# A change to a kernel

A Trainium2 kernel in raw Bass. Each change is traced through the code before it is run; then its result is given, and at the end why.

## The inputs

From the reference program:

~~~python
kernel_name = 'mk_gnn_resnorm_d4_gnn_r64_f66bf6'
~~~

The reference program's inputs, by name, type and shape:

~~~text
x: float32 [100000, 64]
src: int32 [25000]
dst: int32 [25000]
edge_attr_3: float32 [25000, 3]
L0_gnn_Wd1: float32 [3, 64]
L0_gnn_bd1: float32 [64]
L0_gnn_g1: float32 [64]
L0_gnn_b1: float32 [64]
L0_gnn_Wd2: float32 [64, 64]
L0_gnn_bd2: float32 [64]
L0_gnn_g2: float32 [64]
L0_gnn_b2: float32 [64]
L0_gnn_W1: float32 [64, 64]
L0_gnn_W2: float32 [64, 64]
L0_gnn_W3: float32 [64, 64]
L1_gnn_W_l: float32 [64, 64]
L1_gnn_W_r: float32 [64, 64]
L1_gnn_b: float32 [64]
L1_gnn_gamma: float32 [64]
L1_gnn_beta: float32 [64]
L2_gnn_W: float32 [1, 128]
L2_gnn_b: float32 [1]
L3_gnn_W1: float32 [128, 64]
L3_gnn_b1: float32 [128]
L3_gnn_W2: float32 [128, 128]
L3_gnn_b2: float32 [128]
L3_gnn_W3: float32 [64, 128]
L3_gnn_b3: float32 [64]
~~~

## The kernel

This version passes the check below. Parts that the changes do not touch are left out, as marked.

~~~python
import math
import concourse.bass as bass
from concourse import mybir
from contextlib import ExitStack
F32 = mybir.dt.float32
I32 = mybir.dt.int32
BF16 = mybir.dt.bfloat16
F16 = mybir.dt.float16
U8 = mybir.dt.uint8
ALU = mybir.AluOpType
ACT = mybir.ActivationFunctionType
AX = mybir.AxisListType.X
N = 100000
E = 25000
C = 64
H = 128
P = 128
CT = 4
CE = CT * P
ITERS = -(-E // (2 * CE))
EP = ITERS * 2 * CE
NT = EP // P
ST = 10
NODE_ROWS = 8
DN = P * NODE_ROWS
D_FULL = N // DN
D_REST = (N - D_FULL * DN) // NODE_ROWS
D_ITERS = D_FULL // 2
BLOCKS_G1, BLOCKS_OU = 21, 47
# ... lines 30 to 35 stand in the diff
EPS = 1e-5
BIG = 1e30
GELU = "gelu_and_others"
LN_EXP = "natural_log_exp_and_others"
class Plan:
    def __init__(self, nc, ctx):
        self.nc, self.ctx = nc, ctx
    def sb(self, name, shape, dt=F32):
        return self.ctx.enter_context(self.nc.sbuf_tensor(name, shape, dt))
    def dram(self, name, shape, dt=F32):
        return self.nc.dram_tensor(name, shape, dt, kind="Internal").ap()
class Stage:
# ... lines 48 to 53 left out
    def sb(self, name, shape, dt=F32):
        return self.ctx.enter_context(self.nc.sbuf_tensor(f"{self.name}_{name}", shape, dt))
    def ps(self, name, shape, dt=F32):
        return self.ctx.enter_context(self.nc.psum_tensor(f"{self.name}_{name}", shape, dt))
    def sem(self, name):
        s = self.nc.alloc_semaphore(f"{self.name}_{name}")
        self.sems.append(s)
        return s
    def pair(self, name):
        return [self.sem(f"{name}0"), self.sem(f"{name}1")]
# ... lines 64 to 69 left out
def groups(ap, n):
    return ap.rearrange("p (n f) -> p n f", n=n)
def over(ap, f):
    return ap.unsqueeze(2).to_broadcast([ap.shape[0], ap.shape[1], f])
def row(ap, n):
    return ap.rearrange("(a n) -> a n", a=1)
def build(nc, a, out):
    ctx = ExitStack()
    with ctx:
        k = Plan(nc, ctx)
        k.ident = k.sb("ident", [P, P])
        k.ones = k.sb("ones", [P, H])
        k.same = k.sb("same", [P, EP + 4], U8)
        k.last = k.sb("last", [P, NT])
        k.src = k.sb("src", [P, NT], I32)
        k.dst = k.sb("dst", [P, NT], I32)
# ... lines 86 to 94 left out
        k.center = k.sb("center", [P, P])
# ... lines 96 to 116 left out
        k.gram = k.sb("gram", [P, P + 1])
# ... lines 118 to 121 left out
        k.t1 = k.dram("t1", (2 * EP, C)); k.d1 = k.t1
# ... lines 123 to 143 left out
def by_chunk(ap):
    return ap.rearrange("(i t p) f -> i p t f", t=CT, p=P)
def one(ap, i):
    v = ap[bass.ds(i, 1)]
    return v.rearrange("a p t f -> (a p) t f")
def index_stage(nc, k, a):
    Q = NT // 2
    with Stage(nc, "ix") as g:
        ends = g.sb("ends", [Q, 6, 2 * P], I32)
# ... lines 153 to 171 left out
        zeros = g.sem("zeros"); made = g.sem("made")
        dstp = a["dstp"]
        with nc.Block() as block:
# ... lines 175 to 224 left out
            def _(pool):
                gp = nc.gpsimd
# ... lines 227 to 274 left out
            def _(dve):
# ... lines 276 to 292 left out
                v.tensor_copy(endf[:, 4, :], ends[:, 4, :])
                v.tensor_tensor(fore[:, :], ends[:, 4, :], ends[:, 5, :], ALU.not_equal)
# ... lines 295 to 317 left out
                for n in range(2):
                    i = v.tensor_copy(crow[:, n, 0:Q], pr[n][:, :])
                i.then_inc(dsteps, 1)
                dve.wait_ge(dsteps, 2)
                v.tensor_tensor_scan(crow[:, 2, 1:Q + 1], crow[:, 1, 0:Q], crow[:, 0, 0:Q], 0.0, ALU.mult, ALU.add)\
# ... lines 323 to 364 left out
                v.memset(k.center[:, :], 0.0)
                v.memset(k.halves[:, :], 0.0).then_inc(made, 1)
                dve.wait_ge(made, 1)
                for h in range(2):
                    v.memset(k.halves[C * h:C * h + C, h:h + 1], 1.0)
                    v.tensor_scalar(k.center[C * h:C * h + C, C * h:C * h + C],
                                    k.ident[C * h:C * h + C, C * h:C * h + C], -1.0 / C, None, ALU.add)
def reuse(eng, sem, value):
    if not (isinstance(value, int) and value == 0):
        eng.wait_ge(sem, value)
def last_of(j, b):
    return 2 * j + (b + 1)
# ... lines 377 to 395 stand in the diff
        pool.sem_inc(self.passed, 1)
        for t in range(CT):
            for h in range(2):
# ... lines 399 to 406 stand in the diff
    with Stage(nc, "mg") as g:
        pair = lambda name, shape, dt=F32: [g.sb(f"{name}{b}", shape, dt) for b in range(2)]
        attr = g.sb("attr", [P, QUARTER * CE])
        turned_w = g.sb("turned_w", [C, 100])
        inner, mean4 = g.sb("inner", [100, 100]), g.sb("mean4", [100, 100])
# ... lines 412 to 428 left out
        names = ("wide_blank", "wide_in", "ones_in", "attr_in", "blank", "summed_w", "centered_w", "w_turned", "w_flat", "w_inner", "blocks",
                 "inner_in", "product", "prod", "var", "clamped", "ln", "rstd", "scaled0",
                 "first", "gelu1", "second", "added", "sq", "sumsq", "var_ln", "dev", "scaled", "turned", "gelu2",
                 "numbered", "ranks_in", "sides", "values", "equal", "ranked", "own_f", "found_in", "place_in",
                 "same_in", "zero_in", "pos_in")
        e = {n: g.sem(n) for n in names}
        y_in = [g.sem(f"y_in{n}") for n in range(4)]
        with nc.Block() as block:
            @block.gpsimd
            def _(pool):
                gp = nc.gpsimd
                gp.iota(rank_i[:, :], pattern=[[0, 1]], base=1, channel_multiplier=1).then_inc(e["numbered"], 1)
# ... lines 441 to 450 stand in the diff
                    if u >= 4:
                        sp.wait_ge(e["equal"], u - 3)
                    sp.dma_start(y[u % 4][:, :], row(k.wanted[u * CE:(u + 1) * CE], CE).to_broadcast([P, CE]))\
                        .then_inc(y_in[u % 4], 16)
                sp.wait_ge(e["ones_in"], 1)
# ... lines 456 to 469 left out
            def _(pe):
                t = nc.tensor
                def first(j, hf):
                    m = 2 * j + hf
                    reuse(pe, e["gelu1"], max(0, m - 1))
                    for b in range(2):
                        h, at = divmod(2 * j + b, QUARTER)
                        i = t.matmul(pt[hf][C * b:C * b + C, 0:HALF], wide[:, h, :],
                                     attr[0:100, at * CE + hf * HALF:at * CE + hf * HALF + HALF], start=True, stop=True)
                    i.then_inc(e["first"], 1)
                def second(j, hf):
                    m = 2 * j + hf
                    pe.wait_ge(e["gelu1"], m + 1)
                    reuse(pe, e["added"], max(0, m - 1))
# ... lines 484 to 486 left out
                    i.then_inc(e["second"], 1)
# ... lines 488 to 495 left out
                def ranks(u):
                    pe.wait_ge(e["equal"], u + 1)
                    for n in range(CT):
                        cols = slice(n * P, n * P + P)
                        at = u * CT + n
                        t.matmul(prn[:, at, 0:1], E_[u % 2][:, cols], rank[:, :], start=False, stop=False,
                                 skip_group_check=True)
                        for h in range(2):
                            i = t.matmul(prn[:, at, 1:2], sg[u % 3][h][:, cols], one16[:, :], start=False, stop=False,
# ... lines 505 to 606 left out
            def _(dve):
                v = nc.vector
                def center_weights():
                    parts = [(k.wd1[32 * n:32 * n + 4, :], 32 * n, 4) for n in range(4)] + \
                        [(k.wd2[C * h:C * h + C, C * h:C * h + C], C * h, C) for h in range(2)]
                    for w, first, rows in parts:
                        at = rowsum[first:first + rows, 0:1] if rows == 4 else rowsum[first:first + rows, 1:2]
# ... lines 614 to 617 left out
                    for w, first, rows in parts:
                        at = rowsum[first:first + rows, 0:1] if rows == 4 else rowsum[first:first + rows, 1:2]
# ... lines 620 to 631 left out
                def sums(j):
                    for hf in range(2):
                        m = 2 * j + hf
                        dve.wait_ge(e["sq"], m + 1)
                        v.tensor_reduce(out=q[:, m * CT:(m + 1) * CT], in_=groups(zq[hf][:, :], CT), op=ALU.add,
                                        axis=AX).then_inc(e["sumsq"], 1)
# ... lines 638 to 652 left out
                for n in range(4):
                    at = slice(32 * n, 32 * n + 4)
                    v.memset(mean4[at, at], 1.0 / C).then_inc(e["inner_in"], 1)
                dve.wait_ge(e["w_inner"], 1)
                for n in range(4):
                    at = slice(32 * n, 32 * n + 4)
                    v.tensor_copy(inner[at, at], pz[1][at, at]).then_inc(e["inner_in"], 1)
                dve.wait_ge(e["attr_in"], 64)
                for c in range(QUARTER + 2):
# ... lines 662 to 666 left out
                    if c >= 2:
                        at = attr[0:100, (c - 2) * CE:(c - 1) * CE]
# ... lines 669 to 708 left out
class NodeLane:
    def __init__(self, nc, g, k, x, first, count):
        self.nc, self.k, self.x, self.first, self.count = nc, k, x, first, count
        F = NODE_ROWS * C
        self.X = [[g.sb(f"nx{w}{b}", [P, F]) for b in range(2)] for w in range(2)]
        self.Z = [g.sb(f"nz{b}", [P, NODE_ROWS // 2 * (P + 1)]) for b in range(2)]
        self.Q = [g.sb(f"nq{b}", [P, F]) for b in range(2)]
        self.ZT = [g.sb(f"nzt{b}", [P, F]) for b in range(2)]
        self.st = [g.sb(f"nst{b}", [P, 3, NODE_ROWS]) for b in range(2)]
# ... lines 718 to 752 left out
    def dve_center(self, dve, i, w):
        v, d, G = self.nc.vector, self.d, NODE_ROWS
        for b in range(2):
            p = self.parts(i, b)
            dve.wait_ge(self.x_in[w][b], 8 * i + (8 if w else 16))
            v.tensor_reduce(out=self.st[b][0:p, 0, :], in_=groups(self.X[w][b][0:p, :], G), op=ALU.add, axis=AX)\
                .then_inc(d["sum"], 1)
        for b in range(2):
            p = self.parts(i, b)
            dve.wait_ge(d["sum"], last_of(i, b))
            v.scalar_tensor_tensor(groups(self.X[w][b][0:p, :], G), over(self.st[b][0:p, 0, :], C), -1.0 / C,
                                   groups(self.X[w][b][0:p, :], G), ALU.mult, ALU.add).then_inc(d["cen"], 1)
    def act_square(self, act, i, w):
        d = self.d
        for b in range(2):
            p = self.parts(i, b)
            act.wait_ge(d["cen"], last_of(i, b))
            reuse(act, d["sumsq"], 2 * i)
            self.nc.scalar.activation(self.Q[b][0:p, :], self.X[w][b][0:p, :], ACT.Square).then_inc(d["sq"], 1)
    def dve_sumsq(self, dve, i):
        d = self.d
        for b in range(2):
            p = self.parts(i, b)
            dve.wait_ge(d["sq"], last_of(i, b))
            self.nc.vector.tensor_reduce(out=self.st[b][0:p, 1, :], in_=groups(self.Q[b][0:p, :], NODE_ROWS),
                                         op=ALU.add, axis=AX).then_inc(d["sumsq"], 1)
    def act_dev(self, act, i):
        s, d = self.nc.scalar, self.d
        for b in range(2):
            p = self.parts(i, b)
            act.wait_ge(d["sumsq"], last_of(i, b))
            s.activation(self.st[b][0:p, 1, :], self.st[b][0:p, 1, :], ACT.Ln, scale=1.0 / C, bias=self.k.eps[0:p, 0:1])\
                .then_inc(d["ln"], 1)
        for b in range(2):
            p = self.parts(i, b)
            act.wait_ge(d["ln"], last_of(i, b))
            s.activation(self.st[b][0:p, 2, :], self.st[b][0:p, 1, :], ACT.Exp, scale=-0.5).then_inc(d["dev"], 1)
    def dve_norm(self, dve, i, w):
        d = self.d
        for b in range(2):
            p = self.parts(i, b)
            dve.wait_ge(d["dev"], last_of(i, b))
            if not isinstance(i, int) or i >= 1:
                dve.wait_ge(d["gram"], last_of(i, b) - 2)
                dve.wait_ge(self.x1_out[b], 16 * i)
            self.nc.vector.tensor_tensor(
# ... lines 799 to 801 left out
                .to_broadcast([p, NODE_ROWS // 2, 2, C]), ALU.mult).then_inc(d["norm"], 1)
    def pe_turn(self, pe, i, b):
        d, p = self.d, self.parts(i, b)
        pe.wait_ge(d["norm"], last_of(i, b))
        if p == P:
            reuse(pe, d["flat"], 2 * i + b)
            for n in range(NODE_ROWS // 2):
                s = self.nc.tensor.transpose(self.pXT[:, n * P:n * P + P], self.Z[b][:, n * (P + 1):n * (P + 1) + P],
                                             self.k.ident[:, :])
            s.then_inc(d["turned"], 1)
    def pe_gram(self, pe, i, b, pG):
        p = self.parts(i, b)
        for n in range(NODE_ROWS // 2):
            rows = self.Z[b][0:p, n * (P + 1):(n + 1) * (P + 1)]
            s = self.nc.tensor.matmul(pG, rows[:, 0:P], rows, start=False, stop=False, skip_group_check=True)
        s.then_inc(self.d["gram"], 1)
    def act_flat(self, act, i, b):
        d = self.d
        if self.parts(i, b) == P:
            act.wait_ge(d["turned"], last_of(i, b))
            if not isinstance(i, int) or i >= 1:
                act.wait_ge(self.turned_out[b], 16 * i)
            self.nc.scalar.activation(self.ZT[b][:, :], self.pXT[:, :], ACT.Copy).then_inc(d["flat"], 1)
def attention_stage(nc, k, a):
    with Stage(nc, "at") as g:
        pairs = lambda name, shape, dt=F32: [g.sb(f"{name}{b}", shape, dt) for b in range(2)]
        both = lambda name, shape, dt=F32: [pairs(f"{name}{w}", shape, dt) for w in range(2)]
        early = k.early
        W, got = early.W, early.got
        twice = g.sb("twice", [P, P])
        upper = g.sb("upper", [P, P])
        XF = pairs("XF", [P, CE])
        anew = pairs("anew", [P, CE])
        L = pairs("L", [P, CE])
        M = pairs("M", [P, CE + 1])
        A = pairs("A", [P, CE])
        S = pairs("S", [P, CE])
        Y = both("Y", [P, 2 * CT * C])
        N1 = pairs("N1", [P, 2 * CT * C])
        Q = pairs("Q", [P, 2 * CT * C])
# ... lines 842 to 848 stand in the diff
        zero = g.sb("zero", [1, 2 * (P + 1)])
        pA = [g.ps(f"pA{b}", [P, CE]) for b in range(2)]
        pL = [g.ps(f"pL{b}", [P, CE]) for b in range(2)]
        pV = [g.ps(f"pV{b}", [P, CE]) for b in range(2)]
        pG = g.ps("pG", [P, 2, P + 1])
# ... lines 854 to 861 stand in the diff
            return per // 2 * q + (per // 2 if w else per)
        with nc.Block() as block:
            @block.gpsimd
            def _(pool):
# ... lines 866 to 884 stand in the diff
                def edges(q, r):
                    if q is not None:
                        for b in range(2):
                            sp.wait_ge(e["norm"], last_of(q, b))
                            sp.dma_start(one(by_chunk(k.t1), 2 * q + (b + 2 * ITERS)), ends(N1[b])[:, :, 0, :]).then_inc(s1_out[b], 16)
                    if r is not None:
                        for b in range(2):
                            sp.wait_ge(e["znorm"], last_of(r, b))
                            sp.dma_start(one(by_chunk(k.d1), 2 * r + b), groups(Z[b][:, :], CT)).then_inc(d1_out[b], 16)
                def step(q, r, w, more=True):
                    if q is not None and more:
                        lane.sp_load(sp, q + 1, 1 - w)
                    if r is not None:
# ... lines 898 to 905 left out
                with sp.Fori(0, ITERS // 2 - 2) as j:
# ... lines 907 to 911 left out
                for b in range(2):
                    sp.wait_ge(s1_out[b], 16 * ITERS)
# ... lines 914 to 916 left out
            def _(pe):
                t = nc.tensor
                def step(q, r, w):
                    if q is not None:
                        for b in range(2):
                            pe.wait_ge(got[w][b], seen(q, w, 32 * CT))
# ... lines 923 to 929 stand in the diff
                        for b in range(2):
                            pe.wait_ge(e["ends"], last_of(q, b))
# ... lines 932 to 937 stand in the diff
                        for b in range(2):
                            t.matmul(pL[b][:, :], twice[rows[b], :], z[rows[b], :], start=False, stop=True,
                                     skip_group_check=True)
                        for b in range(2):
                            t.matmul(pV[b][:, :], upper[rows[b], :], z[rows[b], :], start=False, stop=True,
                                     skip_group_check=True).then_inc(e["products"], 1)
# ... lines 944 to 958 stand in the diff
                            i.then_inc(e["gram"], 1)
                        lane.pe_turn(pe, r, 1)
                        lane.pe_gram(pe, r, 1, pG[:, 1, :])
                pe.wait_ge(e["starts"], 10)
                pe.wait_ge(ones_z, 2)
# ... lines 964 to 968 left out
            def _(act):
                s = nc.scalar
                s.preload_act_table_set(LN_EXP)
                def step(q, r, w):
                    first = [] if q is None else range(2)
                    second = [] if r is None else range(2)
                    for b in first:
                        act.wait_ge(e["turned"], last_of(q, b))
                        s.activation(XF[b][:, :], pA[b][:, :], ACT.Copy).then_inc(e["ends"], 1)
                    for b in first:
                        reuse(act, e["maxed"], 2 * q)
# ... lines 980 to 988 stand in the diff
                        act.wait_ge(e["sumsq"], last_of(q, b))
                        s.activation(st[b][:, 1, :], st[b][:, 1, :], ACT.Ln, scale=1.0 / C, bias=k.eps[:, 0:1])\
                            .then_inc(e["ln"], 1)
                    for b in first:
                        act.wait_ge(e["ln"], last_of(q, b))
                        s.activation(st[b][:, 2, :], st[b][:, 1, :], ACT.Exp, scale=-0.5).then_inc(e["dev"], 1)
                    for b in second:
                        act.wait_ge(e["back"], last_of(r, b))
                        reuse(act, e["ratio"], 2 * r)
                        s.activation(groups(D[b][:, :], CT), ends(pA[b])[:, :, 0, :], ACT.Ln).then_inc(e["lnsum"], 1)
                    for b in second:
# ... lines 1000 to 1005 left out
                    for b in first:
                        act.wait_ge(e["diffs"], last_of(q, b))
                        s.activation(L[b][:, :], A[b][:, :], ACT.Relu).then_inc(e["bent"], 1)
                        s.activation(A[b][:, :], A[b][:, :], ACT.Relu, scale=-1.0).then_inc(e["bent"], 1)
                    for b in second:
                        act.wait_ge(e["zcen"], last_of(r, b))
                        reuse(act, e["zsumsq"], 2 * r)
                        s.activation(R[b][:, :], Z[b][:, :], ACT.Square).then_inc(e["zsq"], 1)
                    for b in first:
                        act.wait_ge(e["bent"], 4 * q + (2 * b + 2))
                        s.activation(A[b][:, :], A[b][:, :], ACT.Exp, scale=-1.0).then_inc(e["decay"], 1)
                    for b in second:
# ... lines 1018 to 1020 left out
                    for b in second:
                        act.wait_ge(e["zln"], last_of(r, b))
                        s.activation(zt[b][:, 2, :], zt[b][:, 1, :], ACT.Exp, scale=-0.5).then_inc(e["zdev"], 1)
                    for b in first:
                        s.activation(L[b][:, :], L[b][:, :], ACT.Exp, scale=-1.0).then_inc(e["weights"], 1)
# ... lines 1026 to 1029 left out
            def _(dve):
# ... lines 1031 to 1046 left out
                def step(q, r, w):
                    first = [] if q is None else range(2)
                    second = [] if r is None else range(2)
                    for b in second:
                        dve.wait_ge(e["weights"], last_of(r, b))
                        v.tensor_tensor(L[b][high, :], L[b][high, :], pV[b][high, :], ALU.mult)\
                            .then_inc(e["weighed"], 1)
                    for b in second:
                        dve.wait_ge(e["weighed"], last_of(r, b))
# ... lines 1056 to 1076 stand in the diff
                            .then_inc(e["sumsq"], 1)
                    if r is not None:
                        lane.dve_norm(dve, r, 1 - w)
                    for b in first:
                        dve.wait_ge(e["products"], last_of(q, b))
                        v.tensor_copy(M[b][:, 0:1], M[1 - b][:, CE:CE + 1])
                        dve.wait_ge(e["anew"], last_of(q, b))
                        v.tensor_tensor_scan(M[b][:, 1:CE + 1], pL[b][:, :], anew[b][:, :], M[1 - b][:, CE:CE + 1],
                                             ALU.max, ALU.add).then_inc(e["maxed"], 1)
                        dve.wait_ge(e["maxed"], last_of(q, b))
                    for b in first:
                        v.tensor_tensor(A[b][:, :], M[b][:, 0:CE], pL[b][:, :], ALU.subtract)\
                            .then_inc(e["diffs"], 1)
                    if q is not None:
                        lane.dve_sumsq(dve, q)
                    for b in second:
                        dve.wait_ge(e["sums"], last_of(r, b))
                        reuse(dve, d1_out[b], 16 * r)
                        v.tensor_tensor(groups(Z[b][:, :], CT), ends(pA[b])[:, :, 1, :], groups(D[b][:, :], CT),
                                        ALU.mult).then_inc(e["ratio"], 1)
                    for b in second:
                        dve.wait_ge(e["ratio"], last_of(r, b))
                        v.tensor_tensor(groups(Z[b][:, :], CT), groups(Z[b][:, :], CT), ends(Y[1 - w][b])[:, :, 1, :],
                                        ALU.add).then_inc(e["added"], 1)
                    for b in second:
                        dve.wait_ge(e["added"], last_of(r, b))
                        v.tensor_reduce(out=zt[b][:, 0, :], in_=groups(Z[b][:, :], CT), op=ALU.add, axis=AX)\
                            .then_inc(e["zsum"], 1)
                    for b in second:
                        dve.wait_ge(e["zsum"], last_of(r, b))
                        v.scalar_tensor_tensor(groups(Z[b][:, :], CT), over(zt[b][:, 0, :], C), -1.0 / C,
                                               groups(Z[b][:, :], CT), ALU.mult, ALU.add).then_inc(e["zcen"], 1)
                    for b in second:
                        dve.wait_ge(e["zsq"], last_of(r, b))
                        v.tensor_reduce(out=zt[b][:, 1, :], in_=groups(R[b][:, :], CT), op=ALU.add, axis=AX)\
# ... lines 1112 to 1118 stand in the diff
                        dve.wait_ge(e["zdev"], last_of(r, b))
                        v.tensor_tensor(groups(Z[b][:, :], CT), groups(Z[b][:, :], CT), over(zt[b][:, 2, :], C),
                                        ALU.mult).then_inc(e["znorm"], 1)
                by_step(dve, step)
                dve.wait_ge(e["gram"], 2 * ITERS)
                dve.wait_ge(lane.d["gram"], 2 * ITERS)
                v.memset(k.gram[:, :], 0.0).then_inc(lowered, 1)
                v.tensor_copy(lower[:, :, :], pG[C:P, :, :]).then_inc(lowered, 1)
                dve.wait_ge(lowered, 2)
                for at, from_ in ((slice(0, C), slice(C, P)), (slice(P, P + 1), slice(P, P + 1))):
                    g0 = k.gram[0:C, at]
                    v.tensor_tensor(g0, pG[0:C, 1, at], lower[:, 1, from_], ALU.add).then_inc(lowered, 1)
                dve.wait_ge(lowered, 4)
                for at in (slice(0, C), slice(P, P + 1)):
                    v.tensor_tensor(k.gram[0:C, at], k.gram[0:C, at], pG[0:C, 0, at], ALU.subtract).then_inc(lowered, 1)
                dve.wait_ge(lowered, 6)
                for at, from_ in ((slice(0, C), slice(C, P)), (slice(P, P + 1), slice(P, P + 1))):
                    v.tensor_tensor(k.gram[0:C, at], k.gram[0:C, at], lower[:, 0, from_], ALU.subtract)\
                        .then_inc(lowered, 1)
def by_step(eng, step):
    assert ITERS % 2 == 1
# ... lines 1140 to 1142 left out
    with eng.Fori(0, ITERS // 2 - 1) as j:
# ... lines 1144 to 1152 left out
def by_ring(eng, step):
    assert ITERS % 2 == 1
    for q in range(3):
        step(q, q % 2)
    with eng.Fori(0, ITERS // 2 - 1) as j:
        step(2 * j + 3, 1)
        step(2 * j + 4, 0)
def by_two(eng, step):
    step(0, 0)
    step(1, 1)
    with eng.Fori(0, ITERS // 2 - 1) as j:
# ... lines 1164 to 1166 left out
def again(q):
    return not isinstance(q, int) or q >= 2
def stage_columns(nc, cols, w, columns, staged, q):
    nc.gpsimd.tensor_copy(cols[w][:, :], columns[:, bass.ds(2 * CT * q, 2 * CT)]).then_inc(staged, 1)
def gather_rows(nc, pool, cols, passed, table, slot, turned, got, bound, q, w, b):
    if not isinstance(q, int) or q >= 2:
        pool.wait_ge(turned, 2 * q + (b - 3))
    pool.sem_inc(passed, 1)
    for t in range(CT):
        c = b * CT + t
        nc.gpsimd.indirect_dma_start(out=slot(w, b, t), out_offset=None, in_=table,
                                     in_offset=bass.IndirectOffsetOnAxis(ap=cols[w][:, c:c + 1], axis=0),
                                     bounds_check=bound, oob_is_err=False).then_inc(got[w][b], 16)
def gather_loop(nc, pool, k, cols, staged, passed, table, slot, turned, got, bound):
    def step(q, w, more=True):
        pool.wait_ge(staged, q + 1)
        gather_rows(nc, pool, cols, passed, table, slot, turned, got, bound, q, w, 0)
        if more:
            if not isinstance(q, int) or q >= 1:
                for b in range(2):
                    pool.wait_ge(got[1 - w][b], ring_count(q - 1, 1 - w, 16 * CT))
            stage_columns(nc, cols, 1 - w, k.pos, staged, q + 1)
        gather_rows(nc, pool, cols, passed, table, slot, turned, got, bound, q, w, 1)
    stage_columns(nc, cols, 0, k.pos, staged, 0)
    for q in range(3):
        step(q, q % 2)
    with pool.Fori(0, ITERS // 2 - 2) as j:
# ... lines 1194 to 1197 left out
def dense_rows(ap, c):
    first = N - DN if isinstance(c, int) and c == D_FULL else c * DN
    return ap[bass.ds(first, DN)].rearrange("(p n) f -> p (n f)", n=NODE_ROWS)
def one_block(ap, c):
    return ap[bass.ds(c, 1)].rearrange("a p f -> (a p) f")
class DenseLane:
    def __init__(self, nc, g, k, n):
        G, F = NODE_ROWS, NODE_ROWS * C
        self.nc, self.k = nc, k
        sb = lambda name, shape: g.sb(f"{name}{n}", shape)
        self.X = [sb(f"X{w}_", [P, F]) for w in range(2)]
        self.X3 = [sb(f"X3{w}_", [P, F]) for w in range(2)]
        self.XF = [sb(f"XF{w}_", [P, F]) for w in range(2)]
        self.U, self.Q, self.T, self.R, self.UF, self.E, self.O, self.ZF = (
            sb(name, [P, F]) for name in ("U", "Q", "T", "R", "UF", "E", "O", "ZF"))
        self.Q4, self.Y = sb("Q4", [P, F]), sb("Y", [P, F])
        self.H1, self.H2 = sb("H1", [P, 2, F]), sb("H2", [P, 2, F])
        self.st = sb("st", [P, 8, G])
# ... lines 1216 to 1286 left out
        e, st, s = self.e, self.st, self.nc.scalar
# ... lines 1288 to 1291 left out
        e, st, s = self.e, self.st, self.nc.scalar
# ... lines 1293 to 1317 left out
        e, st, s = self.e, self.st, self.nc.scalar
# ... lines 1319 to 1323 left out
        e, st, s = self.e, self.st, self.nc.scalar
# ... lines 1325 to 1434 left out
        e, st, s = self.e, self.st, self.nc.scalar
# ... lines 1436 to 1439 left out
        e, st, s = self.e, self.st, self.nc.scalar
# ... lines 1441 to 1448 left out
class LaneOrder:
    def __init__(self, lane, first, count):
        self.lane, self.first, self.count = lane, first, count
    def of(self, q):
        return tuple(q - d if 0 <= q - d < self.count else None for d in range(3))
    def run(self, eng, step):
        last = self.count - 2 + self.count % 2
# ... lines 1456 to 1479 left out
class LateOrder(LaneOrder):
    def run_late(self, eng, step, late):
        last = 2 * ITERS
# ... lines 1483 to 1510 left out
def override_rows(nc, pool, k, table, width, idx, landing, sems, trips, bound):
    gp = nc.gpsimd
    with pool.Fori(0, trips) as j:
        for b in range(2):
            pool.wait_ge(sems["copied"][b], 16 * j)
            gp.tensor_copy(idx[b][:, :], k.pos[:, bass.ds((2 * j + b) * CT, CT)]).then_inc(sems["staged"], 1)
        for b in range(2):
            pool.wait_ge(sems["staged"], last_of(j, b))
            pool.wait_ge(sems["landed"][b], 16 * j + 16)
            pool.sem_inc(sems["passed"], 1)
            for t in range(CT):
                gp.indirect_dma_start(out=landing[b][:, t * width:(t + 1) * width], out_offset=None, in_=table,
                                      in_offset=bass.IndirectOffsetOnAxis(ap=idx[b][:, t:t + 1], axis=0),
                                      bounds_check=bound, oob_is_err=False).then_inc(sems["got"][b], 16)
def ends(t):
    return t[:, :].rearrange("p (t w c) -> p t w c", t=CT, w=2)
def mean_stage(nc, k, a):
    with Stage(nc, "me") as g:
        pairs = lambda name, shape, dt=F32: [g.sb(f"{name}{b}", shape, dt) for b in range(2)]
        both = lambda name, shape, dt=F32: [pairs(f"{name}{w}", shape, dt) for w in range(2)]
        W = both("W", [P, CT * C])
        X = both("X", [P, CE])
        S = pairs("S", [C, CE])
        XM = pairs("XM", [P, CT * (P + 1)])
        pA = [g.ps(f"pA{b}", [C, CE]) for b in range(2)]
# ... lines 1536 to 1539 left out
        first = ITERS
        count = NODE_PAIRS - first
        lane = NodeLane(nc, g, k, a["x"], first, count)
        got, d1_in, agg_out = ([g.pair(f"{n}{w}_") for w in range(2)] for n in ("got", "d1_in", "agg_out"))
# ... lines 1544 to 1558 left out
        with nc.Block() as block:
            @block.gpsimd
            def _(pool):
                bound = pool.to_reg(2 * EP - 1)
# ... lines 1563 to 1640 left out
            def _(dve):
# ... lines 1642 to 1649 left out
                def step(q, r, w):
# ... lines 1651 to 1654 left out
                    for b in range(2):
                        at = bass.ds((2 * q + b) * CE, CE)
# ... lines 1657 to 1751 left out
def update_stage(nc, k):
    Q2 = NT // 2
    G = 2 * CT
    with Stage(nc, "up") as g:
        pairs = lambda name, shape, dt=F32: [g.sb(f"{name}{b}", shape, dt) for b in range(2)]
        both = lambda name, shape, dt=F32: [pairs(f"{name}{w}", shape, dt) for w in range(2)]
        X = [pairs(f"X{w}_", [P, CE]) for w in range(4)]
        R = [pairs(f"R{w}_", [P, CT * C]) for w in range(4)]
        XF = pairs("XF", [P, 6 * P])
        U = both("U", [P, G * C])
        Q = pairs("Q", [P, G * C])
# ... lines 1763 to 1767 left out
        st = pairs("st", [P, 5, G])
# ... lines 1769 to 1776 left out
        Y = both("Y", [P, G * C])
# ... lines 1778 to 1798 left out
        with nc.Block() as block:
# ... lines 1800 to 1890 left out
            def _(act):
# ... lines 1892 to 1917 left out
                def dev(r, b):
# ... lines 1919 to 1947 left out
            def _(dve):
# ... lines 1949 to 1972 left out
                def norm(r, x, b):
# ... lines 1974 to 2035 left out
def attention2_stage(nc, k):
    Q2 = NT // 2
    G = 2 * CT
    with Stage(nc, "a2") as g:
# ... lines 2040 to 2048 left out
        st = g.sb("st", [P, 2, G])
# ... lines 2050 to 2058 left out
        pA = [g.ps(f"pA{b}", [P, CE]) for b in range(2)]
# ... lines 2060 to 2064 left out
        with nc.Block() as block:
# ... lines 2066 to 2089 left out
            def _(pe):
# ... lines 2091 to 2121 left out
                def back(q, w):
# ... lines 2123 to 2274 left out
def gcn1_stage(nc, k, out):
    with Stage(nc, "g1") as g:
        pairs = lambda name, shape, dt=F32: [g.sb(f"{name}{b}", shape, dt) for b in range(2)]
        both = lambda name, shape, dt=F32: [pairs(f"{name}{w}", shape, dt) for w in range(2)]
        W = both("W", [P, CE])
# ... lines 2280 to 2283 left out
        pA = [g.ps(f"pA{b}", [P, CE]) for b in range(2)]
# ... lines 2285 to 2287 left out
        got, own_in = ([g.pair(f"{n}{w}_") for w in range(2)] for n in ("got", "own_in"))
# ... lines 2289 to 2291 left out
        with nc.Block() as block:
            @block.gpsimd
            def _(pool):
                bound = pool.to_reg(2 * EP - 1)
# ... lines 2296 to 2337 left out
            def _(pe):
# ... lines 2339 to 2356 left out
                def target(q, w, b):
# ... lines 2358 to 2437 left out
            def _(dve):
# ... lines 2439 to 2441 left out
                def scan(q, w, b):
                    at = bass.ds((2 * q + b) * CE, CE)
# ... lines 2444 to 2487 left out
def gcn2_stage(nc, k):
    with Stage(nc, "g2") as g:
        pairs = lambda name, shape, dt=F32: [g.sb(f"{name}{b}", shape, dt) for b in range(2)]
        both = lambda name, shape, dt=F32: [pairs(f"{name}{w}", shape, dt) for w in range(2)]
        W = both("W", [P, CT * H])
# ... lines 2493 to 2499 left out
        Z = pairs("Z", [P, 2 * CT * C])
        pS = [g.ps(f"pS{b}", [P, CE]) for b in range(2)]
        pD = [g.ps(f"pD{b}", [P, CE]) for b in range(2)]
        got, own_in = ([g.pair(f"{n}{w}_") for w in range(2)] for n in ("got", "own_in"))
# ... lines 2504 to 2507 left out
        with nc.Block() as block:
            @block.gpsimd
            def _(pool):
                bound = pool.to_reg(2 * EP - 1)
# ... lines 2512 to 2619 left out
            def _(dve):
# ... lines 2621 to 2623 left out
                def scan(q, b):
                    at = bass.ds((2 * q + b) * CE, CE)
# ... lines 2626 to 2651 left out
def output_stage(nc, k, a, out):
    with Stage(nc, "ou") as g:
        pairs = lambda name, shape, dt=F32: [g.sb(f"{name}{b}", shape, dt) for b in range(2)]
        both = lambda name, shape, dt=F32: [pairs(f"{name}{w}", shape, dt) for w in range(2)]
        W = both("W", [P, CE])
# ... lines 2657 to 2661 left out
        Q = pairs("Q", [P, CT * C])
        st = pairs("st", [P, 5, CT])
# ... lines 2664 to 2670 left out
        staged = g.sem("staged"); sent = g.sem("sent"); passed = g.sem("passed")
        pA = [g.ps(f"pA{b}", [P, CE]) for b in range(2)]
# ... lines 2673 to 2675 left out
        got, own_in, x3_in, scattered = ([g.pair(f"{n}{w}_") for w in range(2)]
# ... lines 2677 to 2679 left out
        with nc.Block() as block:
            @block.gpsimd
            def _(pool):
                in_tables, in_out = pool.to_reg(2 * EP - 1), pool.to_reg(N - 1)
                def scatter(q, w):
# ... lines 2685 to 2693 left out
                    for b in range(2):
                        pool.wait_ge(copied, last_of(q, b))
                        pool.sem_inc(passed, 1)
                        for t in range(CT):
                            c = b * CT + t
                            nc.gpsimd.indirect_dma_start(
                                out=out, out_offset=bass.IndirectOffsetOnAxis(ap=ways[w][:, c:c + 1], axis=0),
                                in_=F[w][b][:, t * C:(t + 1) * C], in_offset=None,
                                bounds_check=in_out, oob_is_err=False).then_inc(scattered[w][b], 16)
# ... lines 2703 to 2917 left out
            def _(dve):
# ... lines 2919 to 2924 left out
                def scan(q, b):
                    at = bass.ds((2 * q + b) * CE, CE)
# ... lines 2927 to 2988 left out
                def sumsq(f):
# ... lines 2990 to 2993 left out
                def norm(f):
                    for b in range(2):
                        dve.wait_ge(e["dev"], last_of(f, b))
                        v.tensor_tensor(part(f, b), O4(b), over(st[b][:, 4, :], C), ALU.mult).then_inc(e["norm"], 1)
# ... lines 2998 to 3042 left out
def dense_stage(nc, k, out):
    G = NODE_ROWS
    with Stage(nc, "de") as g:
        a, b = DenseLane(nc, g, k, 0), DenseLane(nc, g, k, 1)
        W = g.sb("W", [P, G * C])
        V = [g.sb(f"V{h}", [P, CT * C]) for h in range(2)]
        cols = [g.sb(f"cols{w}", [P, G], I32) for w in range(2)]
        got, kept = g.pair("got"), g.pair("kept")
        staged = g.sem("staged"); passed = g.sem("passed"); weighed = g.sem("weighed"); dotted = g.sem("dotted")
        pairs = (FIRST_G1 + 1) // 2
        assert (FIRST_G1 + 1) % 2 == 0 and pairs % 2 == 1
        def second(i):
# ... lines 3055 to 3066 left out
        with nc.Block() as block:
            @block.gpsimd
            def _(pool):
                bound = pool.to_reg(2 * EP - 1)
# ... lines 3071 to 3074 left out
                def gather(q, w, h):
                    if not isinstance(q, int) or q >= 1:
                        pool.wait_ge(kept[h], q)
                    pool.sem_inc(passed, 1)
                    for t in range(CT):
                        nc.gpsimd.indirect_dma_start(
                            out=V[h][:, t * C:t * C + C], out_offset=None, in_=k.t2,
                            in_offset=bass.IndirectOffsetOnAxis(ap=cols[w][:, h * CT + t:h * CT + t + 1], axis=0),
                            bounds_check=bound, oob_is_err=False).then_inc(got[h], 16)
                        if t == 1:
                            if h == 1:
                                keep(q, 0)
                            elif not isinstance(q, int) or q >= 1:
                                keep(q - 1, 1)
# ... lines 3089 to 3306 left out
~~~

## The check

Each version is built for the chip and then run in the instruction-level simulator with its race detector on. The run must end, and the outputs must be finite and agree with the reference within bounds. A version can fail by a data race, a semaphore race, a deadlock, NaN or inf, wrong values, a read of memory that it has not written, or a refusal by the build. The simulator fills memory that was never written with NaN and refuses most reads of bytes that still belong to an earlier tile.

## Change 1, to the kernel above

~~~diff
--- before.py
+++ after.py
@@ -30,6 +30,7 @@
 FIRST_OU = D_FULL - BLOCKS_OU
 FIRST_G1 = FIRST_OU - BLOCKS_G1
 NONE = 1 << 20
+RING = 8
 BEFORE = P + 1
 QUARTER = -(-2 * ITERS // 4)
 NODE_PAIRS = D_FULL // 2 + 1
@@ -377,19 +378,22 @@
 class EarlyRows:
     def __init__(self, nc, g, k, table):
         self.nc, self.k, self.table = nc, k, table
-        self.W = [[g.sb(f"W{w}{b}", [P, 2 * CT * C]) for b in range(2)] for w in range(2)]
+        self.W = [[g.sb(f"W{w}{b}", [P, 2 * CT * C]) for b in range(2)] for w in range(RING)]
         self.idx = [g.sb(f"idx{w}", [P, 4 * CT], I32) for w in range(2)]
         self.got = [g.pair(f"got{w}_") for w in range(2)]
         self.zeros, self.staged, self.passed = g.sem("zeros"), g.sem("staged"), g.sem("passed")
     def clear(self, pool):
-        for w in range(2):
+        for w in range(RING):
             for b in range(2):
                 self.nc.gpsimd.memset(self.W[w][b][:, :], 0.0).then_inc(self.zeros, 1)
-        pool.wait_ge(self.zeros, 4)
-    def stage(self, q, w):
+        pool.wait_ge(self.zeros, 2 * RING)
+    def stage(self, pool, q, w):
+        if not isinstance(q, int) or q >= 2:
+            for b in range(2):
+                pool.wait_ge(self.got[w % 2][b], 16 * CT * q - (0 if w % 2 == 0 else 16 * CT))
         gp, at = self.nc.gpsimd, bass.ds(2 * CT * q, 2 * CT)
-        gp.tensor_copy(self.idx[w][:, 0:2 * CT], self.k.src[:, at])
-        gp.tensor_copy(self.idx[w][:, 2 * CT:4 * CT], self.k.dst[:, at]).then_inc(self.staged, 1)
+        gp.tensor_copy(self.idx[w % 2][:, 0:2 * CT], self.k.src[:, at])
+        gp.tensor_copy(self.idx[w % 2][:, 2 * CT:4 * CT], self.k.dst[:, at]).then_inc(self.staged, 1)
     def bring(self, pool, bound, q, w, b):
         if b == 0:
             pool.wait_ge(self.staged, q + 1)
@@ -399,8 +403,8 @@
                 c = (2 * h + b) * CT + t
                 self.nc.gpsimd.indirect_dma_start(
                     out=self.W[w][b][:, (2 * t + h) * C:(2 * t + h + 1) * C], out_offset=None, in_=self.table,
-                    in_offset=bass.IndirectOffsetOnAxis(ap=self.idx[w][:, c:c + 1], axis=0),
-                    bounds_check=bound, oob_is_err=False).then_inc(self.got[w][b], 16)
+                    in_offset=bass.IndirectOffsetOnAxis(ap=self.idx[w % 2][:, c:c + 1], axis=0),
+                    bounds_check=bound, oob_is_err=False).then_inc(self.got[w % 2][b], 16)
 def edge_stage(nc, k, a):
     UNITS = 2 * ITERS
     HALF = CE // 2
@@ -441,10 +445,11 @@
                 gp.iota(own_i[:, :], pattern=[[P, NT]], base=EP, channel_multiplier=1).then_inc(e["numbered"], 1)
                 k.early.clear(pool)
                 bound = pool.to_reg(N - 1)
-                for w in range(2):
-                    k.early.stage(w, w)
-                    for b in range(2):
-                        k.early.bring(pool, bound, w, w, b)
+                k.early.stage(pool, 0, 0)
+                for q in range(RING):
+                    k.early.bring(pool, bound, q, q, 0)
+                    k.early.stage(pool, q + 1, q + 1)
+                    k.early.bring(pool, bound, q, q, 1)
             @block.sync
             def _(sp):
                 def wanted(u):
@@ -842,7 +847,6 @@
         Z = pairs("Z", [P, CT * C])
         R = pairs("R", [P, CT * C])
         D = pairs("D", [P, CT * C])
-        em = pairs("em", [P, CT * C])
         st = pairs("st", [P, 3, 2 * CT])
         zt = pairs("zt", [P, 3, CT])
         lower = g.sb("lower", [C, 2, P + 1])
@@ -854,8 +858,8 @@
         lane = NodeLane(nc, g, k, a["x"], 0, ITERS)
         s1_out = g.pair("s1_out"); d1_out = g.pair("d1_out")
         summing = g.sem("summing"); ones_z = g.sem("ones_z"); lowered = g.sem("lowered"); blank = g.sem("blank")
-        e = {n: g.sem(n) for n in ("starts", "turned", "ends", "anew", "products", "maxed", "diffs", "bent", "weights", "decay", "weighed", "summed", "back",
-                                   "ratio", "added", "sum", "cen", "sq", "sumsq", "ln", "dev", "norm", "masked",
+        e = {n: g.sem(n) for n in ("starts", "turned", "ends", "anew", "shown", "products", "maxed", "diffs", "bent", "weights", "decay", "weighed", "summed", "back",
+                                   "ratio", "added", "cen", "sq", "sumsq", "ln", "dev", "masked", "norm",
                                    "gram", "lnsum", "sums", "zsum", "zcen", "zsq", "zsumsq", "zln", "zdev", "znorm")}
         low, high = slice(0, C), slice(C, P)
         def seen(q, w, per):
@@ -866,19 +870,15 @@
                 bound = pool.to_reg(N - 1)
                 def gather(q, w, more=True):
                     for b in range(2):
-                        pool.wait_ge(e["turned"], 2 * q + (b - 3))
-                        pool.wait_ge(e["cen"], 2 * q + (b - 3))
+                        pool.wait_ge(e["turned"], 2 * q + (b + 1 - 2 * RING))
                         early.bring(pool, bound, q, w, b)
                         if b == 0 and more:
-                            for bb in range(2):
-                                pool.wait_ge(got[1 - w][bb], seen(q - 1, 1 - w, 32 * CT))
-                            early.stage(q + 1, 1 - w)
-                for bb in range(2):
-                    pool.wait_ge(got[0][bb], seen(0, 0, 32 * CT))
-                early.stage(2, 0)
-                with pool.Fori(0, ITERS // 2 - 1) as j:
-                    gather(2 * j + 2, 0)
-                    gather(2 * j + 3, 1)
+                            early.stage(pool, q + 1, w + 1)
+                trips = (ITERS - 1 - RING) // RING
+                assert ITERS == RING * (trips + 1) + 1 and RING % 2 == 0
+                with pool.Fori(0, trips) as j:
+                    for w in range(RING):
+                        gather(RING * j + (RING + w), w)
                 gather(ITERS - 1, 0, more=False)
             @block.sync
             def _(sp):
@@ -923,7 +923,7 @@
                             if q >= 2:
                                 pe.wait_ge(e["ratio"], 2 * q - 2)
                             for n in range(CT):
-                                i = t.transpose(pA[b][:, n * P:n * P + P], W[w][b][:, n * P:n * P + P], k.ident[:, :])
+                                i = t.transpose(pA[b][:, n * P:n * P + P], W[q % RING][b][:, n * P:n * P + P], k.ident[:, :])
                             i.then_inc(e["turned"], 1)
                         z = k.z[:, q * CE:(q + 1) * CE]
                         rows = low, high
@@ -932,6 +932,12 @@
                             reuse(pe, e["diffs"], 2 * q)
                             t.matmul(pL[b][:, :], k.w_logit[:, :], XF[b][:, :], start=True, stop=False,
                                      skip_group_check=True)
+                        for b in range(2):
+                            for n in range(CT):
+                                i = t.matmul(pA[b][:, n * P:n * P + P], XF[b][:, n * P:n * P + P], k.center[:, :],
+                                             start=True, stop=True)
+                            i.then_inc(e["shown"], 1)
+                        for b in range(2):
                             reuse(pe, e["weighed"], 2 * q)
                             t.matmul(pV[b][:, :], k.w_value[:, :], XF[b][:, :], start=True, stop=False,
                                      skip_group_check=True)
@@ -944,15 +950,17 @@
                     if r is not None:
                         for b in range(2):
                             pe.wait_ge(e["summed"], last_of(r, b))
+                            if q is not None:
+                                pe.wait_ge(e["sq"], last_of(q, b))
                             for n in range(CT):
                                 i = t.transpose(pA[b][:, n * P:n * P + P], S[b][:, n * P:n * P + P], k.ident[:, :])
                             i.then_inc(e["back"], 1)
                         lane.pe_turn(pe, r, 0)
                         lane.pe_gram(pe, r, 0, pG[:, 1, :])
                         for b in range(2):
-                            pe.wait_ge(e["masked"], last_of(r, b))
+                            pe.wait_ge(e["norm"], last_of(r, b))
                             for n in range(CT // 2):
-                                m = em[b][:, n * P:n * P + P]
+                                m = ends(N1[b])[:, 2 * n:2 * n + 2, 1, :]
                                 t.matmul(pG[:, 0, 0:P], m, m, start=False, stop=False, skip_group_check=True)
                                 i = t.matmul(pG[:, 0, P:P + 1], m, k.ones[:, 0:1], start=False, stop=False,
                                              skip_group_check=True)
@@ -980,9 +988,13 @@
                         s.activation(anew[b][:, :], k.same[:, bass.ds((2 * q + b) * CE + 1, CE)], ACT.Copy,
                                      scale=BIG, bias=-BIG).then_inc(e["anew"], 1)
                     for b in first:
-                        act.wait_ge(e["cen"], last_of(q, b))
+                        act.wait_ge(e["shown"], last_of(q, b))
+                        if not isinstance(q, int) or q >= 2:
+                            act.wait_ge(e["added"], 2 * q + (b - 3))
+                            act.wait_ge(e["norm"], 2 * q + (b - 3))
+                        s.activation(Y[w][b][:, :], pA[b][:, :], ACT.Copy).then_inc(e["cen"], 1)
                         reuse(act, e["sumsq"], 2 * q)
-                        s.activation(Q[b][:, :], Y[w][b][:, :], ACT.Square).then_inc(e["sq"], 1)
+                        s.activation(Q[b][:, :], pA[b][:, :], ACT.Square).then_inc(e["sq"], 1)
                     if q is not None:
                         lane.act_square(act, q, w)
                     for b in first:
@@ -1056,21 +1068,8 @@
                         v.tensor_tensor_scan(S[b][:, :], A[b][:, :], L[b][:, :], S[1 - b][:, CE - 1:CE],
                                              ALU.mult, ALU.add).then_inc(e["summed"], 1)
                         dve.wait_ge(e["summed"], last_of(r, b))
-                    for b in first:
-                        dve.wait_ge(got[w][b], seen(q, w, 32 * CT))
-                        v.tensor_reduce(out=st[b][:, 0, :], in_=groups(W[w][b][:, :], 2 * CT), op=ALU.add, axis=AX)\
-                            .then_inc(e["sum"], 1)
-                    for b in first:
-                        dve.wait_ge(e["sum"], last_of(q, b))
-                        v.scalar_tensor_tensor(groups(Y[w][b][:, :], 2 * CT), over(st[b][:, 0, :], C), -1.0 / C,
-                                               groups(W[w][b][:, :], 2 * CT), ALU.mult, ALU.add).then_inc(e["cen"], 1)
                     if q is not None:
                         lane.dve_center(dve, q, w)
-                    for b in second:
-                        reuse(dve, e["gram"], 2 * r)
-                        v.tensor_tensor(groups(em[b][:, :], CT), ends(N1[b])[:, :, 1, :],
-                                        over(k.last[:, bass.ds((2 * r + b) * CT, CT)], C), ALU.mult)\
-                            .then_inc(e["masked"], 1)
                     for b in first:
                         dve.wait_ge(e["sq"], last_of(q, b))
                         v.tensor_reduce(out=st[b][:, 1, :], in_=groups(Q[b][:, :], 2 * CT), op=ALU.add, axis=AX)\
@@ -1112,7 +1111,14 @@
                             .then_inc(e["zsumsq"], 1)
                     for b in first:
                         dve.wait_ge(e["dev"], last_of(q, b))
+                        target = st[b][:, 2, :].rearrange("p (t w) -> p w t", w=2)[:, 1, :]
+                        v.tensor_tensor(target, target, k.last[:, bass.ds((2 * q + b) * CT, CT)], ALU.mult)\
+                            .then_inc(e["masked"], 1)
+                    for b in first:
+                        dve.wait_ge(e["masked"], last_of(q, b))
+                        dve.wait_ge(e["cen"], last_of(q, b))
                         reuse(dve, s1_out[b], 16 * q)
+                        reuse(dve, e["gram"], 2 * q)
                         v.tensor_tensor(groups(N1[b][:, :], 2 * CT), groups(Y[w][b][:, :], 2 * CT),
                                         over(st[b][:, 2, :], C), ALU.mult).then_inc(e["norm"], 1)
                     for b in second:
~~~

### Trace

1. The hunks in order.
 - `RING = 8` is new.
 - `EarlyRows`: `W` goes from 2x2 to 8x2 tiles, `clear` waits for 16, `stage` gains waits on `got`, and `idx` and `got` go by `w % 2`.
 - `edge_stage`: eight rounds are brought early and nine staged.
 - `attention_stage` buffers: `em` goes.
 - Semaphores: `shown` is added, `sum` goes.
 - Pool `gather`: waits on `turned` only, with ring slots.
 - PE: `W[q % RING]`; new matmuls of `XF` with `k.center` into `pA[b]`; `back` also waits on `sq`; gram reads `N1`.
 - ACT: waits on `shown`, copies `pA[b]` to `Y`, squares `pA[b]`.
 - DVE: the sum, centring and `em` blocks go; `masked` now scales `st[b][:, 2, :]`; norm waits on `masked`, `cen` and `gram`.

2. Trip counts. ITERS = ceil(25000/1024) = 25. `trips = (25 - 1 - 8) // 8` = 2, and 8*(2+1)+1 = 25, so the assert holds. The loop covers q = 8..15 and 16..23, then `gather(24, 0, more=False)`. Slots are q mod 8, and 24 mod 8 = 0. Every round is brought exactly once.

3. Does `stage` wait for the right count? One `bring` adds 8*16 = 128 to `got[w % 2][b]`. stage(8) waits for 64*8 = 512, four rounds (0, 2, 4, 6). stage(9) waits for 64*9-64 = 512, rounds 1, 3, 5, 7. stage(24) waits for 1536, twelve even rounds 0..22. Each is the total of everything issued on that semaphore, so `idx` is overwritten only after its last reader has landed, and `bring(q+2)` never shares a semaphore with an unfinished `bring(q)`. PE's `seen(q, w, 128)` gives 64q+128 for even q and 64q+64 for odd q, the same totals. The Trainium skill warns about two DMAs in flight on one semaphore; the waits in `stage` keep different rounds apart. `staged` reaches 9 in `edge_stage`, and bring(8) needs 9. This closes.

4. Slot reuse in `W`. `pool.wait_ge(e["turned"], 2 * q + (b + 1 - 2 * RING))` at q=8, b=0 is 1, and at q=24, b=1 is 34 = last_of(16, 1). The DVE readers of `W` are removed, so only the transposes read it in the printed lines. Memsets come first: 16 increments, and `wait_ge(self.zeros, 2 * RING)`. Closed.

5. Space. `W` grows from 8 to 32 KiB per partition, and `em` gives back 4 KiB. The stage totals rest on omitted allocations and cannot be formed. No PSUM tensor is added.

6. The new values. `XF[b]` holds (end, channel) on partitions. `XF.T @ center` gives edges by 128 columns. `k.center` is built in `index_stage` as two diagonal blocks of identity minus 1/C over zeros, so the result is the centred row in the layout of `W`. All four matmuls have `start=True, stop=True` in one bank. Each clears has_written bits but not data, and nothing accumulates there. Values agree.

7. Who orders the new occupancy of `pA[b]`? Writing the centred product over the turned rows is covered: PE has waited `e["ends"]` for both b. Next, ACT waits `shown` and reads `pA[b]` twice, for `Y` (`cen`) and for `Q` (`sq`). After that PE may overwrite `pA[b]` at two places: the `back` transposes, and the transposes of the next q. The first has `if q is not None: pe.wait_ge(e["sq"], last_of(q, b))`. ACT is strict FIFO, so `sq` also covers the earlier copy.

8. Is the second place covered? In a middle trip, q=10: `pe.wait_ge(e["ratio"], 18)` needs the ratio of round 8, which follows `back` of round 8 in step 9. That `back` waited for sq(9), so the reads of round 9 are covered. At q=2 the wait is ratio >= 2, round 0, whose `back` ran in step 1 after sq(1). Covered. The value 2q-2 also shows r = q-1, so step 0 has no r.

9. Trips 0 and 1 by hand. PE step 0: wait `got[0][b]`, transposes, `turned`; wait `ends`; pL; centred matmuls, `shown` = 1, 2; pV with `reuse(..., 0)` skipped; the `z` matmuls, `products`. The r block is skipped, and with it the only wait on `sq`. PE step 1: `pe.wait_ge(got[1][b], 128)`, and `if q >= 2` is false, so there is no `ratio` wait. The transposes of `W[1][b]` then write `pA[b]`. `got[1]` comes from gathers issued in `edge_stage` and says nothing about ACT.

10. Could an indirect edge cover it? The printed PE waits from shown(0) to the first transposes of step 1 are only `got[1]`. `ends(0)` precedes the centred matmuls and orders only the XF copy. ACT's `Y[0][b]` copy and its square of `pA[b]` start after `shown`, and nothing printed makes PE wait for them. The PE step body is wholly printed; lines 964 to 968, which call it, are not. In the version before, the only reader in round 0 was the XF copy, so `ends` sufficed; this change adds two readers and guards only `back`. The accesses are an ACT read and a TensorE write in the same bank and all quadrants. The Trainium skill's PSUM page has this as a `PSUM_COLLISION` when the two coincide, and the hardware does not arbitrate. About six full-width matmuls stand between, so they may not overlap in time, but there is no ordering.

11. Remaining places: `Y[w][b]` reuse. ACT waits `added` and `norm` at 2q+b-3 = last_of(q-2, b); both are reached by DVE step q-1. DVE reads `Y` after `cen`. Closed.

12. `N1` reuse: norm(q) waits gram 2q, produced in PE step q, which needs sq(q), summed(q-1) and lane norms, all earlier in DVE step q. No cycle among the printed waits. Gram reads after `norm` of r. `masked` scales only the odd groups, the dst ends, and `s1_out` stores only end 0. `wait_ge(e["masked"])` orders the scalar product before norm. The operand `m` is now [P, 2, 64] with step 128; dim 0 still gives the partitions, and later dims are element steps, which is legal in form.

13. Ranking. The unordered overwrite of `pA[b]` by the q=1 transposes against ACT's two reads of round 0 is present on every schedule and comes at the start of the attention stage. The space sum and the three-dim matmul operand are open but show no fault. The forecast is a data race on PSUM.

Verdict before the run: it fails with a data race (chance of passing: 12 in 100).

### Result

The version was refused by the build.

~~~text
AssertionError: matmul: the stationary operand (lhsT) lowers to [[512, 128], [128, 2], [1, 64]], which must be a [K, M] pattern with exactly one free dimension (got 3 dims including the partition dim); slice or rearrange lhsT so its free dims merge (the compiler back end: "RHS AP can only have one free dimension")
  line 135, in build: attention_stage(nc, k, a)
  line 916, in attention_stage: @block.tensor
  line 975, in _: step(q if q < ITERS else None, q - 1 if q else None, q % 2)
  line 964, in step: t.matmul(pG[:, 0, 0:P], m, m, start=False, stop=False, skip_group_check=True)
~~~

## Trying a fix

The message refuses the stationary operand `[[512, 128], [128, 2], [1, 64]]`: 128 partitions, then two free dims. `N1[b]` holds 2 * 4 * 64 = 512 columns; `ends(N1[b])[:, 2 * n:2 * n + 2, 1, :]` takes two 64-column ends 128 apart, which cannot merge. The change set this off by replacing contiguous `em`; step 12 wrongly called it legal. A repair must give `lhsT` one free dim. One `t` at a time supplies it, without restoring `em`. All four products can accumulate in `pG[0:C, 0, :]`, since the tail subtracts both diagonal halves anyway; the upper half then keeps its starting values, likely zeros. The other new stationary slices are contiguous. Separately, steps 9 and 10 show round 1 overwriting `pA[b]` without waiting for `sq`; a wait there closes that hidden fault.

~~~diff
--- before.py
+++ after.py
@@ -923,4 +923,6 @@
                             if q >= 2:
                                 pe.wait_ge(e["ratio"], 2 * q - 2)
+                            if q == 1:
+                                pe.wait_ge(e["sq"], last_of(0, b))
                             for n in range(CT):
                                 i = t.transpose(pA[b][:, n * P:n * P + P], W[q % RING][b][:, n * P:n * P + P], k.ident[:, :])
@@ -960,8 +962,8 @@
                         for b in range(2):
                             pe.wait_ge(e["norm"], last_of(r, b))
-                            for n in range(CT // 2):
-                                m = ends(N1[b])[:, 2 * n:2 * n + 2, 1, :]
-                                t.matmul(pG[:, 0, 0:P], m, m, start=False, stop=False, skip_group_check=True)
-                                i = t.matmul(pG[:, 0, P:P + 1], m, k.ones[:, 0:1], start=False, stop=False,
+                            for n in range(CT):
+                                m = ends(N1[b])[:, n, 1, :]
+                                t.matmul(pG[0:C, 0, 0:C], m, m, start=False, stop=False, skip_group_check=True)
+                                i = t.matmul(pG[0:C, 0, P:P + 1], m, k.ones[:, 0:1], start=False, stop=False,
                                              skip_group_check=True)
                             i.then_inc(e["gram"], 1)
~~~

Each `m` becomes 128 partitions by 64 adjacent columns, so the refusal goes; four 64-wide products sum to the same diagonal total as two 128-wide ones. The `sq` wait needs only `shown` of round 0, already issued, so it adds no cycle. Risks are the left-out start of `pG`, whose upper half must be zero, and further ordering or space faults in left-out lines that the refusal hid. A pass is moderately likely. Chance of passing: 68 in 100.

The patched version passed the check.

The run confirms that the patch cures the fault for the check; the patched version was not run on a chip. No run tested the `sq` wait alone, so it is not proven that the check would have reported that fault. Zeros in the upper half of `pG[:, 0, :]` rest on left-out lines, as the try said. `pG[0:C, 0, :]` takes twice as many products, and subtracting `lower[:, 0, from_]` is likely redundant now.

## Why change 1 failed

The rule comes from the message: outside the DoubleRow perf modes, a stationary operand must have exactly one free dimension, so two dimensions of more than one element pass only if they merge: the outer step must equal the inner step times the inner count. Here the outer step is 128 and the inner run is 64. The removed `em[b][:, n * P:n * P + P]` was a compacted copy of end 1, one flat run, and so met it.

The second rule is that a TensorE write over a PSUM tile must be ordered after the tile's earlier readers on other engines, by a direct wait or through a chain of waits. Before the change `ends` gave that in round 0; the change added two later reads by ACT.

On a chip. The build refuses this version, so no program exists and nothing reaches a chip.

The trace in hindsight. Step 12 went wrong. It wrote the shape and closed it with "dim 0 still gives the partitions, and later dims are element steps, which is legal in form". That partition rule does not limit the free dimensions of a stationary operand, which the step never tested. `em` also served to compact end 1, so removing it should have raised the question. Step 13 called the operand open, then ranked the race first, although a refusal by the build precedes any run.

The second fault, in steps 9 and 10, is supported by the printed lines.

Step 5 has a wrong number: `em` was two tiles of [128, 256] fp32, 1 KiB per partition each, so removing it gives back 2 KiB and not 4 KiB. The refusal does not depend on this.

To carry over. When a change feeds a new view to a matmul as lhsT, for instance in place of a compacting copy, write the view as [step, count] pairs and check that its free dimensions merge into one, before weighing any fault that needs a run.
